# A change to a kernel

A Trainium2 kernel in raw Bass. Each change is traced through the code before it is run; then its result is given, and at the end why.

## The inputs

From the reference program:

~~~python
kernel_name = 'mk_adj_preln_d2_adj_r2_d8d229'
~~~

The reference program's inputs, by name, type and shape:

~~~text
x: float32 [3327, 256]
adj: float32 [3327, 3327]
L0_gnn_W: float32 [256, 256]
L0_gnn_b: float32 [256]
L1_gnn_W1: float32 [256, 64]
L1_gnn_W2: float32 [64, 64]
L1_gnn_W3: float32 [256, 64]
L1_gnn_U1: float32 [2, 256, 256]
L1_gnn_U2: float32 [2, 256, 256]
L1_gnn_U3: float32 [2, 256, 256]
L1_gnn_gamma: float32 [256]
L1_gnn_beta: float32 [256]
~~~

## The kernel

This version passes the check below. Parts that the changes do not touch are left out, as marked.

~~~python
import math
import numpy as np
import concourse.bass as bass
from concourse import mybir
class Idx:
    def __init__(self, g, off, base=0, unroll=2):
        self.g, self.off, self.base, self.unroll = g, off, base, unroll
        self.static = isinstance(g, int)
        self.t = unroll * g + off
        self.n = unroll * g + (off + base)
        self.slot = off % 2
        self.third = off % 3
        self.use = unroll // 2 * g + (off + base) // 2
# ... lines 14 to 16 left out
    def inside(self, tiles):
        return not self.static or 0 <= self.t < tiles
# ... lines 19 to 21 left out
def gnn_program(nc, x, adj, W, b, W1, W2, W3, U1, U2, U3, gamma, beta, out):
    f32, f16, i32 = mybir.dt.float32, mybir.dt.float16, mybir.dt.int32
    ALU, ACT, AX = mybir.AluOpType, mybir.ActivationFunctionType, mybir.AxisListType
    P = 128
    N, D = x.shape
    DA = W2.shape[0]
    KD = D // P
    T = -(-N // P)
    NP = T * P
    LAST = N - (T - 1) * P
    EPS = 1e-5
    SCALE = 1024.0
    NUCLEUS = 0.9
# ... lines 35 to 38 left out
    TCH = [(c, min(7, T - c)) for c in range(0, T, 7)]
    HCH = [(c, min(8, T - c)) for c in range(0, T, 8)]
    NT, NH = len(TCH), len(HCH)
    TAKES = [(q, 0, 2, w) for q, (c, w) in enumerate(LCH[:-1])] + [(len(LCH) - 1, 0, 1, LCH[-1][1]), (len(LCH) - 1, 1, 1, N - HW - LCH[-1][0])]
    NL, NM = len(TAKES), 2 * len(LCH)
    RANGE = math.log(N / (1 - NUCLEUS)) + 0.01
# ... lines 45 to 51 stand in the diff
    SORTED = (32, 64)
    WSUB = (N + 1) // 4
    MARGIN = 0.65
    MOVES = []
    for rough, fine in zip(ROUGH, BISECTIONS):
        half = RANGE / 2 ** (rough + 1) + (MARGIN if rough else 0.0)
# ... lines 58 to 76 stand in the diff
    FEW_ROUNDS = 8
    ALL_ROUNDS = -(-N // 8)
    LOOKS = 2
    BIG = 2.0 ** 40
    TAKE = 6
# ... lines 82 to 89 left out
    def sb(name, shape, dt):
        return nc.alloc_sbuf_tensor(name, shape, dt)
    sem_names = {}
    def sem(name):
        if name not in sem_names:
            sem_names[name] = nc.alloc_semaphore(name)
        return sem_names[name]
    def sem2(name):
        return [sem(f"{name}_{u}") for u in range(2)]
# ... lines 99 to 101 left out
    at = [sb(f"at{u}", [P, T, P], f16) for u in range(2)]
    pb_all = sb("pb_all", [P, 3 * NP], f32)
    pb = [pb_all[:, u * NP:(u + 1) * NP] for u in range(3)]
    below = sb("below", [P, N + 8], f32)
    junk_v = sb("junk_v", [P, NP], f16)
    junk_a = sb("junk_a", [P, NP], f16)
# ... lines 108 to 116 left out
    ident16 = sb("ident16", [P, P], f16)
# ... lines 118 to 160 left out
    qo = sb("qo", [DA, P], f32)
    negmax = [sb(f"negmax{u}", [P, 1], f32) for u in range(3)]
# ... lines 163 to 169 stand in the diff
    most = sb("most", [P, 2, KMAX], f32)
    ends = sb("ends", [P, 4], f32)
    lo_t, hi_t, lo_m, hi_m = (ends[:, n:n + 1] for n in range(4))
    lows, highs = ends[:, 1:3], ends[:, 0:4:3]
    lower, upper = ends[:, 0:4:2], ends[:, 1:4:2]
    cur = sb("cur", [P, 2], f32)
    is_lower = sb("is_lower", [P, 1], i32)
    is_upper = sb("is_upper", [P, 1], i32)
    frac = sb("frac", [P, 4], f32)
# ... lines 179 to 181 left out
    top8 = sb("top8", [P, 8], f32)
    take8 = sb("take8", [P, 8], f32)
    run9 = sb("run9", [P, 9], f32)
    run8 = sb("run8", [P, 8], f32)
# ... lines 186 to 197 stand in the diff
    tick = sb("tick", [1, 1 + LOOKS], f32)
    rkept = [sb(f"rkept{u}", [P, 1], f32) for u in range(2)]
    small = junk_v[:, :].bitcast(f32)
    widths = (8 * GMAX,) * 5 + (RMAX, RMAX + 1, RMAX, RMAX, GMAX, 2 * NL)
    starts = [sum(widths[:k]) for k in range(len(widths))]
    ones_r, cand, rest, same, rank, top, run, taken, left, full, peaks = (small[:, a:a + w] for a, w in zip(starts, widths))
# ... lines 204 to 212 left out
    class Chain:
        def __init__(self, eng, name, base=0):
            self.eng, self.sem, self.base, self.count = eng, sem(name), base, 0
        def link(self, ins, hold=False):
            self.count += 1
            ins.then_inc(self.sem, 1)
            self.eng.wait_ge(self.sem, self.base + self.count)
            if hold:
                nc.vector.memset(tick[:, 0:1], 0.0)
        def add(self, ins):
            self.count += 1
            ins.then_inc(self.sem, 1)
        def wait(self):
            self.eng.wait_ge(self.sem, self.base + self.count)
        def all_done(self):
            self.eng.wait_ge(self.sem, self.base + self.count)
            nc.vector.memset(tick[:, 0:1], 0.0)
    def inverse_deviation(dve, call, name, base, scale, t0, t1):
        ch = Chain(dve, name, base=base)
        ts = slice(t0, t1)
        ch.link(nc.vector.tensor_scalar(ve[:, ts], mv[:, ts, 1], EPS, None, ALU.add))
        dve.sem_inc(sem("ln_var"), 1)
# ... lines 235 to 242 left out
        ch = inverse_deviation(dve, call, "ln_chain", 7 * call, scale, 0, T)
# ... lines 244 to 249 left out
    def sweep(eng, first, loop_from, groups, last, body, base=0, unroll=2):
# ... lines 251 to 270 left out
    with nc.Block() as block:
        @block.sync
        def _(sp):
# ... lines 274 to 306 left out
        def _(pool):
# ... lines 308 to 422 left out
        def _(pe):
# ... lines 424 to 434 left out
            def body(i):
# ... lines 436 to 462 left out
                if k.inside(T):
# ... lines 464 to 466 left out
                    for c in range(KD):
                        last = nc.tensor.matmul(bank[5][:, 0:D], zt[:, c, :], w_sb[:, c, :], start=(c == 0), stop=(c == KD - 1))
# ... lines 469 to 471 left out
    with nc.Block() as block:
        @block.sync
        def _(sp):
# ... lines 475 to 487 left out
        def _(dve):
# ... lines 489 to 532 left out
        def _(pool):
# ... lines 534 to 539 left out
        def _(act):
            layernorm_sqrt(act, 1)
            act.wait_ge(sem("ln_ready"), 2)
            def turned(g):
# ... lines 544 to 547 left out
                for c in range(KD):
                    nc.scalar.activation(xT[g % 2][:, c, 0:n], bank[2 * (g % 2) + c][:, 0:n], ACT.Copy).then_inc(sem("XT"), 1)
# ... lines 550 to 557 left out
        def _(pe):
            def turn(g):
# ... lines 560 to 563 left out
                for c in range(KD):
                    for t in range(n):
                        last = nc.tensor.transpose(bank[2 * (g % 2) + c][:, t * P:(t + 1) * P], xa[:, t0 + t, c * P:(c + 1) * P], ident[:, :])
                last.then_inc(sem("XT_psum"), 1)
            turn(0)
            for g, (t0, n) in enumerate(GROUPS):
# ... lines 570 to 575 left out
                for q, w in enumerate((wq_sb, w3_sb)):
                    for c in range(KD):
                        last = nc.tensor.matmul(bank[4 + 2 * (g % 2) + q][0:DA, 0:n * P], w[:, c, :], xT[g % 2][:, c, 0:n * P],
                                                start=(c == 0), stop=(c == KD - 1))
                last.then_inc(sem("qk_psum"), 1)
    def diffusion_step(s):
        first = s == 0
        AB, EARLY, SUB = ACT_BISECTIONS[s], EARLY_BISECTIONS[s], ROUGH[s]
        G, R = SEGMENTS[s], SORTED[s]
        def S(name):
# ... lines 586 to 591 stand in the diff
        def after(eng, name, i, per=1, more=0):
            if not i.static or i.n > 0:
                eng.wait_ge(S(name), per * i.n + more)
# ... lines 595 to 598 left out
        with nc.Block() as block:
            @block.sync
            def _(sp):
                def body(i):
                    j, k = i + 1, i + -1
                    if j.inside(T):
                        after(sp, "sx_psum", j + -1)
                        sp.dma_start(at[j.slot][:, :, :].rearrange("p t c -> p (t c)"), adjT_d[dyn(j)])\
                            .then_inc(S2("at_loaded")[j.slot], 16)
# ... lines 608 to 664 left out
            def _(pool):
                if first:
                    for v in pb:
                        nc.gpsimd.memset(v[:, N:NP], 0.0).then_inc(S("p_pad"), 1)
                def spread(i):
                    pool.wait_ge(S2("sx_lo")[i.slot], sums_copied(i))
                    after(pool, "fbT_psum", i + -1)
                    for n, dst in enumerate((xf_sb, xb_sb)):
                        nc.gpsimd.tensor_tensor(dst[i.slot][:, :], t_hi[:, n, :], t256[i.slot][:, n, :], ALU.add).then_inc(S2("xfb")[i.slot], 1)
                def add_z(k):
# ... lines 675 to 690 stand in the diff
                            .then_inc(S2("fb_lo")[k.slot], 1)
                        nc.gpsimd.tensor_tensor(fb_sb[:, 3 * D:4 * D], xk_sb[:, :], fb_sb[:, 2 * D:3 * D], ALU.subtract)\
                            .then_inc(S2("fb_lo")[k.slot], 1)
                    if not first and i.inside(T):
# ... lines 695 to 700 stand in the diff
                    pool.wait_ge(sem("x1_in"), 16)
                    for t in range(T):
                        nc.gpsimd.tensor_tensor(x1_in[:, t, :], x1_in[:, t, :], beta_bc, ALU.add).then_inc(sem("x1_beta"), 1)
# ... lines 704 to 774 stand in the diff
                        nc.scalar.activation(qo[:, :], bank[7][0:DA, D:D + P], ACT.Copy)
                        nc.scalar.activation(key_tiles(1, q.t, 1), bank[7][0:DA, D + P:D + 2 * P], ACT.Copy)\
                            .then_inc(S("qk_done"), 1)
                    for c, (t0, n) in enumerate(TCH):
                        if k.inside(T):
# ... lines 780 to 782 left out
                            nc.scalar.activation(pt[sl][:, 0:n * P], pt_ps[sl][:, 0:n * P], ACT.Copy).then_inc(S2("pt")[sl], 1)
                        if first and c == 1 and (k + -1).inside(T):
                            queries_keys(k + -1)
                        if not first and c == 1 and (k + -1).inside(T):
                            y = k + -1
                            act.wait_ge(S("z_psum"), y.n + 1)
# ... lines 789 to 796 stand in the diff
                        if first:
# ... lines 798 to 806 stand in the diff
                        nc.scalar.activation(zt[:, 0:4, :].rearrange("p k c -> p (k c)"), bank[7][:, :], ACT.Copy,
# ... lines 808 to 814 stand in the diff
                            for n, sc in enumerate((rinv, cinv)):
                                nc.scalar.activation(t256[i.slot][:, n, :], bank[5][:, D:2 * D], ACT.Copy, scale=sc[:, i.t, :])\
# ... lines 817 to 824 left out
                    if first and k.inside(T):
# ... lines 826 to 828 left out
                        nc.scalar.activation(fb[:, 0:D], xf_sb[k.slot][:, :], ACT.Copy).then_inc(S2("fb_hi")[k.slot], 1)
                        act.wait_ge(S2("fb_lo")[1 - k.slot], 2 * (k + 1).use)
# ... lines 831 to 837 stand in the diff
                if not first:
                    layernorm_sqrt(act, 3, T - 2, T)
            @block.vector
            def _(dve):
                K = 2 + BISECTIONS[s]
                W8 = (N + 1) // G
                aim = AIM[s]
                if first:
                    nc.vector.memset(ones8[:, :], 1.0)
                    nc.vector.memset(ones_r[:, :], 1.0)
                    for u in range(3):
# ... lines 849 to 859 stand in the diff
                    dve.wait_ge(S("search_consts"), 1)
                def search(i):
# ... lines 862 to 871 stand in the diff
                    AB = ACT_BISECTIONS[s]
                    if i.static and i.t == 0:
                        AB = FIRST_BISECTIONS[s]
                    for e in range(AB, BISECTIONS[s]):
                        if e < ACT_BISECTIONS[s]:
                            ch = Chain(dve, "step_fill", base=sum(fill.values()))
                        else:
                            ch = main
                        ch.link(nc.vector.scalar_tensor_tensor(out=below[:, 0:N], in0=p, scalar=th[:, 2 + e:3 + e], in1=p,
                                                               op0=ALU.is_ge, op1=ALU.mult, accum_out=ms[:, 2 + e:3 + e]))
# ... lines 882 to 888 stand in the diff
                            fill[s, e] = ch.count
# ... lines 890 to 906 stand in the diff
                                                               op0=ALU.mult, op1=ALU.mult))
                        ch.link(nc.vector.tensor_tensor(to, hi_t, frac[:, 3:4], ALU.subtract))
                    bracket(K)
                    if first:
                        spread(i + -1)
                        add_z(i + -2)
                    for v in range(VERIFIED[s]):
# ... lines 914 to 921 stand in the diff
                    if not VERIFIED[s]:
                        towards(cur[:, 0:1])
                        cut = cur[:, 0:1]
                    ch.link(nc.vector.scalar_tensor_tensor(out=below[:, 0:N], in0=p, scalar=cut, in1=p,
                                                           op0=ALU.is_lt, op1=ALU.mult, accum_out=below_sum[:, :]))
# ... lines 927 to 941 left out
                    C, q = 8 * G, cand[:, 0:8 * G]
                    by_segment = [v[:, 0:C].rearrange("p (g e) -> p g e", e=8)[:, :, 7] for v in (cand, same, rank)]
# ... lines 944 to 952 stand in the diff
                    ch.link(nc.vector.tensor_reduce(left_max[:, :], left[:, 0:R], AX.X, ALU.max))
                    dve.wait_ge(S2("xo")[i.slot], i.use)
                    nc.vector.reciprocal(rkept[i.slot][:, :], run9[:, 0:1])
# ... lines 956 to 979 left out
                    dve.sem_inc(S("unsettled"), 1)
# ... lines 981 to 983 left out
                    else:
                        for g in [*range(LATE_SEGMENTS, G), *range(LATE_SEGMENTS)]:
# ... lines 986 to 989 left out
                            elif g < LATE_SEGMENTS:
                                ch.add(ins)
                        answer(i, 1)
                        ch.all_done()
                        ch.add(nc.vector.tensor_tensor(p[:, 0:LATE], p[:, 0:LATE], below[:, 0:LATE], ALU.subtract))
# ... lines 995 to 1010 stand in the diff
                def look(i, n):
                    dve.wait_ge(S("any_un"), LOOKS * i.n + n)
                    nc.vector.memset(tick[:, n:n + 1], 0.0)
                    return dve.value_load(any_un[0:1, n - 1:n].bitcast(i32))
                def spread(i):
# ... lines 1016 to 1020 left out
                    for n, (dst, sc) in enumerate(((xf_sb, rinv), (xb_sb, cinv))):
                        nc.vector.scalar_tensor_tensor(out=dst[i.slot][:, :], in0=bank[5][:, 0:D],
                                                       scalar=sc[:, i.t, :], in1=t256[i.slot][:, n, :],
                                                       op0=ALU.mult, op1=ALU.add).then_inc(S2("xfb")[i.slot], 1)
                def add_z(k):
                    if not k.inside(T):
                        return
                    if first:
# ... lines 1029 to 1031 left out
                        nc.vector.tensor_tensor(y_sb[k.slot][:, :], bank[7][:, 0:D], xa[:, k.t, :], ALU.add).then_inc(S2("y_done")[k.slot], 1)
# ... lines 1033 to 1035 left out
                def take_logits(j, c0, c1):
# ... lines 1037 to 1041 left out
                    for c in range(c0, c1):
# ... lines 1043 to 1046 left out
                        nc.vector.tensor_scalar(halves_of_p[:, h:h + n, a:a + w], halves_of_bank[:, h:h + n, 0:w], 1.0, -3.0e38,
                                                ALU.mult, ALU.max, accum_out=mine[:, c:c + 1]).then_inc(S("logits_free"), 1)
                    if c1 < NL:
# ... lines 1050 to 1063 stand in the diff
                            dve.wait_ge(S("kept_late"), i.t + 1)
                        c2 = Chain(dve, "step_settle_1", base=5 * i.n)
                        c2.link(nc.vector.tensor_tensor(p, p, d, ALU.max))
                        c2.link(nc.vector.scalar_tensor_tensor(out=d, in0=p, scalar=hi_t, in1=p,
# ... lines 1068 to 1079 stand in the diff
                        c2.link(nc.vector.reciprocal(rkept[i.slot][:, :], run9[:, 0:1]), hold=True)
                        assert c2.count == 5, c2.count
                    with dve.Else():
                        dve.sem_inc(S("any_un"), 1)
                        dve.sem_inc(S("settle_1"), 5)
                        dve.sem_inc(S("settle_2"), TAKE * FEW_ROUNDS)
                        dve.sem_inc(S("settle_3"), TAKE * ALL_ROUNDS)
                        dve.sem_inc(S("unsettled"), 1)
                    dve.sem_inc(S("masked"), 1)
                def finish(t0, t1):
                    ch = Chain(dve, "aggregate", base=t0)
                    for t in range(t0, t1):
                        ch.add(nc.vector.bn_aggr(mv[:, t, :], stats[:, t, :]))
                    ch.wait()
                    inverse_deviation(dve, 3 if t0 else 2, "out_chain", 6 if t0 else 0, 1.0, t0, t1)
                    dve.wait_ge(sem("scale_in"), 32)
                    for h, (u0, n) in enumerate(OUT_GROUPS if t0 == 0 else [(t0, t1 - t0)]):
                        if t0 == 0:
                            dve.wait_ge(sem("y_in"), 16 * len(OUT_GROUPS))
                        for t in range(u0, u0 + n):
                            y = y_sb[t % 2][:, :] if t0 else yall[:, t, :]
                            nc.vector.scalar_tensor_tensor(out=yall[:, t, :], in0=y, scalar=mv[:, t, 0:1], in1=gamma_bc,
                                                           op0=ALU.subtract, op1=ALU.mult).then_inc(sem("out_scaled"), 1)
                        dve.wait_ge(sem("out_scaled"), u0 + n)
                        dve.wait_ge(sem("x1_beta"), u0 + n)
                        for t in range(u0, u0 + n):
                            nc.vector.scalar_tensor_tensor(out=yall[:, t, :], in0=yall[:, t, :], scalar=ly[:, t, :], in1=x1_in[:, t, :],
                                                           op0=ALU.mult, op1=ALU.add).then_inc(sem("out_done"), 1)
# ... lines 1108 to 1124 left out
            def _(pe):
                def logits(j):
                    pe.wait_ge(S2("q_loaded")[j.slot], 32 * (j.use + 1))
                    before, k = j + -1, j + -3
                    for c, (c0, w) in enumerate(LCH):
                        if c >= 2:
                            pe.wait_ge(S("logits_free"), NL * j.n + c - 1)
                        else:
                            if before.inside(T):
                                pe.wait_ge(S("logits_free"), NL * before.n + (3, NL)[c])
# ... lines 1135 to 1141 left out
                def count_flags(i, n):
                    pe.wait_ge(S("unsettled"), LOOKS * i.n + n + 1)
                    nc.tensor.matmul(bank[0][0:1, n:n + 1], unsettled[:, :], ones8[:, 0:1], start=True, stop=True)\
                        .then_inc(S("any_psum"), 1)
                def body(i):
                    k, m = i + -1, i + 2
                    if k.inside(T):
# ... lines 1149 to 1153 left out
                        pe.wait_ge(S("search"), links[s] * (k.t + 1) + sum(links[q] for q in range(s)) * T)
                        pe.wait_ge(S("p_pad"), 3)
                        def transposes(c):
# ... lines 1157 to 1161 left out
                            for t in range(n):
                                last = nc.tensor.transpose(pt_ps[sl][:, t * P:(t + 1) * P], p[:, (t0 + t) * P:(t0 + t + 1) * P], ident[:, :])
                            last.then_inc(S2("pt_psum")[sl], 1)
                        def product(c):
# ... lines 1166 to 1168 left out
                            for t in range(n):
                                last = nc.tensor.matmul(bank[4][:, 0:D], pt[sl][:, t * P:(t + 1) * P], xa[:, t0 + t, :],
# ... lines 1171 to 1183 left out
                    if k.inside(T):
# ... lines 1185 to 1191 left out
                        for n, src in enumerate((xf_sb, xb_sb)):
                            for c in range(KD):
                                q = n * KD + c
                                last = nc.tensor.transpose(bank[7][:, q * P:(q + 1) * P], src[k.slot][:, c * P:(c + 1) * P], ident[:, :])
# ... lines 1196 to 1198 left out
                        for c in range(KD):
                            last = nc.tensor.transpose(bank[4][:, D + c * P:D + (c + 1) * P], xo_sb[k.slot][:, c * P:(c + 1) * P], ident[:, :])
# ... lines 1201 to 1232 left out
def kernel(**inputs):
# ... lines 1234 to 1239 left out
    for name in _INS:
        a = _np.ascontiguousarray(inputs[name])
        arrays[f"in_{name}_dram"] = a
        args.append(nc.dram_tensor(f"in_{name}_dram", a.shape, _mybir.dt.from_np(a.dtype), kind="ExternalInput").ap())
# ... lines 1244 to 1247 left out
~~~

## The check

Each version is built for the chip and then run in the instruction-level simulator with its race detector on. The run must end, and the outputs must be finite and agree with the reference within bounds. A version can fail by a data race, a semaphore race, a deadlock, NaN or inf, wrong values, a read of memory that it has not written, or a refusal by the build. The simulator fills memory that was never written with NaN and refuses most reads of bytes that still belong to an earlier tile.

## Change 1, to the kernel above

~~~diff
--- before.py
+++ after.py
@@ -45,7 +45,7 @@
     ROUGH = (0, 2)
     BISECTIONS = (5, 3)
     ACT_BISECTIONS = (3, 3)
-    EARLY_BISECTIONS = (1, 2)
+    EARLY_BISECTIONS = (0, 2)
     AIM = (12.0, 12.0)
     VERIFIED = (0, 2)
     SEGMENTS = (8, 16)
@@ -58,19 +58,10 @@
         MOVES.append([RANGE / 2 ** (e + 2) for e in range(rough)] + [half / 2 ** (e + 1) for e in range(fine)])
     GMAX, RMAX = max(SEGMENTS), max(SORTED)
     KMAX = 2 + max(b + v for b, v in zip(BISECTIONS, VERIFIED)) + 1
-    MOST = max(ACT_BISECTIONS)
-    def halves(rough, fine):
-        ends = [0, 3 if rough else 2]
-        for e in range(rough + fine):
-            tail = 4 if e < rough else 5
-            more = 0 if e == rough + fine - 1 else 2 if e < rough - 1 else 3
-            for n in (2 if e < rough else 1, tail + more):
-                ends.append(ends[-1] + n)
-        return ends
     FIRST_BISECTIONS = (1, 0)
-    HALVES = [halves(r, f) for r, f in zip(ROUGH, ACT_BISECTIONS)]
-    FIRST_HALVES = [halves(r, f) for r, f in zip(ROUGH, FIRST_BISECTIONS)]
-    ACT_LINKS = [h[-1] for h in HALVES]
+    LEVELS = [[r + f] + [r + a] * (T - 1) for r, f, a in zip(ROUGH, FIRST_BISECTIONS, ACT_BISECTIONS)]
+    def levels_before(q, t):
+        return sum(LEVELS[v][w] for v in range(q + 1) for w in range(t % 3, T if v < q else t, 3))
     fill = {}
     LATE_SEGMENTS = SEGMENTS[1] // 2
     LATE = LATE_SEGMENTS * ((N + 1) // SEGMENTS[1])
@@ -163,7 +154,7 @@
     points = [sb(f"points{u}", [P, 2, KMAX], f32) for u in range(3)]
     thr = [v[:, 0, :] for v in points]
     mass = [v[:, 1, :] for v in points]
-    target = sb("target", [P, 1], f32)
+    targets = [sb(f"target{u}", [P, 1], f32) for u in range(3)]
     nucleus_pad = sb("nucleus_pad", [P, 1], f32)
     factor = sb("factor", [P, 1], f32)
     least = sb("least", [P, 2, KMAX], f32)
@@ -186,12 +177,8 @@
     took = sb("took", [P, 1], f32)
     left_max = sb("left_max", [P, 1], f32)
     below_sum = sb("below_sum", [P, 1], f32)
-    log_t = [sb(f"log_t{u}", [P, MOST + max(ROUGH) + 1], f32) for u in range(3)]
     rough_t = [sb(f"rough_t{u}", [P, max(ROUGH)], f32) for u in range(3)]
-    rough_n = [sb(f"rough_n{u}", [P, max(ROUGH)], f32) for u in range(3)]
-    minus_t = [sb(f"minus_t{u}", [P, MOST], f32) for u in range(3)]
-    n_t = [sb(f"n_t{u}", [P, MOST], f32) for u in range(3)]
-    over = [sb(f"over{u}", [P, 6], f32) for u in range(3)]
+    over = [sb(f"over{u}", [P, 8], f32) for u in range(3)]
     unsettled = sb("unsettled", [P, 1], f32)
     none = sb("none", [P, 1], f32)
     any_un = sb("any_un", [P, LOOKS], f32)
@@ -586,6 +573,8 @@
             return sem(f"step_{name}")
         def S2(name):
             return sem2(f"step_{name}")
+        def S3(name):
+            return [sem(f"step_{name}_{u}") for u in range(3)]
         def step_sweep(eng, body):
             for i in range(-2, T + 2):
                 body(Idx(0, i, s * T, 6))
@@ -675,16 +664,55 @@
                     pool.wait_ge(S("z_copy"), k.t + 1)
                     pool.wait_ge(S2("y_loaded")[k.slot], 16 * (k.use_here + 1))
                     nc.gpsimd.tensor_tensor(y_sb[k.slot][:, :], z_sb, y_sb[k.slot][:, :], ALU.add).then_inc(S("y_sum"), 1)
+                def goal(j):
+                    u = j.third
+                    pool.wait_ge(S("exp"), j.n + 1)
+                    share = nucleus_pad[:, :] if j.t == T - 1 else NUCLEUS
+                    nc.gpsimd.tensor_scalar(targets[u][:, :], mass[u][:, 0:1], share, None, ALU.mult)
+                    nc.gpsimd.tensor_scalar(over[u][:, 5:6], mass[u][:, 0:1], (NUCLEUS - 1.0) * WSUB / N, None, ALU.mult)
+                    ch.link(nc.gpsimd.tensor_scalar(over[u][:, 6:7], mass[u][:, 0:1], NUCLEUS - 1.0, None, ALU.mult))
+                def level(j, e):
+                    if not j.inside(T) or e >= LEVELS[s][j.t]:
+                        return
+                    u, last, f = j.third, e == LEVELS[s][j.t] - 1, e - SUB
+                    if e == 0:
+                        goal(j)
+                    o = over[u]
+                    t = rough_t[u][:, e:e + 1] if f < 0 else thr[u][:, 2 + f:3 + f]
+                    to = rough_t[u][:, e + 1:e + 2] if f < -1 else thr[u][:, 3 + f:4 + f]
+                    up, down = math.exp(MOVES[s][e]), math.exp(-MOVES[s][e])
+                    w, enough = (WSUB, o[:, 5:6]) if f < 0 else (N, o[:, 6:7])
+                    pool.wait_ge(S3("sums")[u], levels_before(s, j.t) + e + 1)
+                    ch.link(nc.gpsimd.tensor_scalar(o[:, 2:3], o[:, 1:2], float(w), t, ALU.add, ALU.mult))
+                    ch.link(nc.gpsimd.tensor_scalar(o[:, 3:4], o[:, 2:3], -0.5, o[:, 0:1], ALU.mult, ALU.add))
+                    if f + 1 < BISECTIONS[s]:
+                        ch.link(nc.gpsimd.tensor_scalar(o[:, 4:5], o[:, 3:4], enough, up - down, ALU.is_ge, ALU.mult))
+                        nc.gpsimd.tensor_scalar(to, o[:, 4:5], down, t, ALU.add, ALU.mult).then_inc(S3("point")[u], 1)
+                    else:
+                        pool.sem_inc(S3("point")[u], 1)
+                    if f >= 0:
+                        m = nc.gpsimd.tensor_tensor(mass[u][:, 2 + f:3 + f], o[:, 3:4], mass[u][:, 0:1], ALU.add)
+                        if last:
+                            m.then_inc(S("p_ready"), 1)
+                    elif last:
+                        pool.wait_ge(S3("point")[u], levels_before(s, j.t) + e + 1)
+                        pool.sem_inc(S("p_ready"), 1)
+                pool.wait_ge(S("search_consts"), 1)
+                ch = Chain(pool, f"step_levels_{s}")
                 def body(i):
-                    j, k = i + 1, i + -1
+                    j, k, m = i + 1, i + -1, i + 2
                     if not first and k.inside(T):
                         spread(k)
                     if not first and (i + -2).inside(T):
                         add_z(i + -2)
-                    if j.inside(T):
-                        pool.wait_ge(S2("at_loaded")[j.slot], 16 * (j.use + 1))
-                        nc.gpsimd.tensor_tensor(at[j.slot][:, j.t, :], at[j.slot][:, j.t, :], ident16[:, :], ALU.add)\
-                            .then_inc(S2("st_ready")[j.slot], 1)
+                    if i.inside(T):
+                        pool.wait_ge(S2("at_loaded")[i.slot], 16 * (i.use + 1))
+                        nc.gpsimd.tensor_tensor(at[i.slot][:, i.t, :], at[i.slot][:, i.t, :], ident16[:, :], ALU.add)\
+                            .then_inc(S2("st_ready")[i.slot], 1)
+                    for e in range(EARLY, SUB + ACT_BISECTIONS[s]):
+                        level(j, e)
+                    if not first:
+                        level(m, 0)
                     if first and k.inside(T):
                         pool.wait_ge(S2("fb_hi")[k.slot], 3 * (k.use + 1))
                         nc.gpsimd.tensor_tensor(fb_sb[:, D:2 * D], xf_sb[k.slot][:, :], fb_sb[:, 0:D], ALU.subtract)\
@@ -695,6 +723,8 @@
                         pool.wait_ge(S("below_late"), i.t + 1)
                         late = pb[i.third][:, LATE:N]
                         nc.gpsimd.tensor_tensor(late, late, below[:, LATE:N], ALU.subtract).then_inc(S("kept_late"), 1)
+                    if not first:
+                        level(m, 1)
                 step_sweep(pool, body)
                 if not first:
                     pool.wait_ge(sem("scale_in"), 32)
@@ -704,71 +734,38 @@
             @block.scalar
             def _(act):
                 act.wait_ge(S("search_consts"), 1)
-                def bisect(j, n):
+                relus = Chain(act, "step_relu_sum", base=sum(sum(LEVELS[q]) for q in range(s)))
+                signs = {}
+                def exponentials(j):
                     u = j.third
-                    p, o, ln = pb[u][:, 0:N], over[u], log_t[u]
-                    ch = Chain(act, "step_bisect", base=ACT_LINKS[s] * j.t + ACT_LINKS[0] * T * s)
-                    AB, ends = ACT_BISECTIONS[s], HALVES[s]
-                    if j.static and j.t == 0:
-                        AB, ends = FIRST_BISECTIONS[s], FIRST_HALVES[s]
-                        if n > 2 * (SUB + AB):
-                            return
-                    ch.count = ends[n]
-                    e = (n - 1) // 2
-                    f, part = e - SUB, p[:, 0:WSUB]
+                    p = pb[u][:, 0:N]
+                    act.wait_ge(S("negmax"), j.n + 1)
+                    nc.scalar.activation(p, p, ACT.Exp, bias=negmax[u][:, :], accum_out=mass[u][:, 0:1]).then_inc(S("exp"), 1)
+                def sums(j, n):
+                    e, second = n // 2, n % 2
+                    if e >= LEVELS[s][j.t]:
+                        return
+                    u = j.third
+                    w = WSUB if e < SUB else N
+                    t = rough_t[u][:, e:e + 1] if e < SUB else thr[u][:, 2 + e - SUB:3 + e - SUB]
+                    before = levels_before(s, j.t)
                     if n == 0:
-                        act.wait_ge(S("negmax"), j.n + 1)
-                        ch.link(nc.scalar.activation(p, p, ACT.Exp, bias=negmax[u][:, :], accum_out=mass[u][:, 0:1]))
-                        if SUB:
-                            ch.add(nc.scalar.activation(o[:, 5:6], mass[u][:, 0:1], ACT.Copy, scale=1.0 - NUCLEUS))
-                        ch.link(nc.scalar.activation(o[:, 4:5], mass[u][:, 0:1], ACT.Copy, scale=-NUCLEUS))
-                    elif n % 2 == 1 and f < 0:
-                        ch.link(nc.scalar.activation(junk_a[:, 0:WSUB], part, ACT.Relu, scale=-1.0, bias=rough_t[u][:, e:e + 1],
-                                                     accum_out=o[:, 0:1]))
-                        ch.add(nc.scalar.activation(o[:, 2:3], o[:, 0:1], ACT.Identity, scale=N / WSUB, bias=o[:, 5:6]))
-                    elif n % 2 == 1:
-                        ch.link(nc.scalar.activation(junk_a[:, 0:N], p, ACT.Relu, bias=minus_t[u][:, f:f + 1], accum_out=o[:, 0:1]))
+                        act.wait_ge(S("exp"), j.n + 1)
+                    elif not second:
+                        act.wait_ge(S3("point")[u], before + e)
+                    if not second:
+                        if signs:
+                            act.wait_ge(signs["sem"], signs["count"])
+                        nc.scalar.activation(junk_a[:, 0:w], pb[u][:, 0:w], ACT.Relu, scale=-1.0, bias=t, accum_out=over[u][:, 0:1])\
+                            .then_inc(S("relu_sum"), 1)
                     else:
-                        if f < 0:
-                            t, q = rough_t[u][:, e:e + 1], rough_n[u][:, e:e + 1]
-                            ch.link(nc.scalar.activation(junk_a[:, 0:WSUB], part, ACT.Sign, scale=-1.0, bias=t, accum_out=o[:, 1:2]))
-                            ch.link(nc.scalar.activation(o[:, 1:2], o[:, 1:2], ACT.Identity, scale=t, bias=q))
-                            ch.link(nc.scalar.activation(o[:, 3:4], o[:, 1:2], ACT.Sign, scale=-0.5 * N / WSUB, bias=o[:, 2:3]))
-                        else:
-                            m = mass[u][:, 2 + f:3 + f]
-                            ch.link(nc.scalar.activation(junk_a[:, 0:N], p, ACT.Sign, bias=minus_t[u][:, f:f + 1], accum_out=o[:, 1:2]))
-                            ch.link(nc.scalar.activation(o[:, 2:3], o[:, 1:2], ACT.Identity, scale=thr[u][:, 2 + f:3 + f], bias=n_t[u][:, f:f + 1]))
-                            ch.link(nc.scalar.activation(m, o[:, 2:3], ACT.Identity, scale=0.5, bias=o[:, 0:1]))
-                            ch.link(nc.scalar.activation(o[:, 3:4], m, ACT.Sign, bias=o[:, 4:5]))
-                        g = f + 1
-                        if g < AB:
-                            ch.add(nc.scalar.activation(ln[:, e + 1:e + 2], o[:, 3:4], ACT.Identity, scale=MOVES[s][e], bias=ln[:, e:e + 1]))
-                        nt = thr[u][:, 2 + g:3 + g] if g >= 0 else rough_t[u][:, e + 1:e + 2]
-                        ch.link(nc.scalar.activation(nt, o[:, 3:4], ACT.Exp, scale=MOVES[s][e], bias=ln[:, e:e + 1]))
-                        if g < 0:
-                            ch.link(nc.scalar.activation(rough_n[u][:, e + 1:e + 2], nt, ACT.Copy, scale=float(WSUB)))
-                        elif g < AB:
-                            ch.add(nc.scalar.activation(minus_t[u][:, g:g + 1], nt, ACT.Copy, scale=-1.0))
-                            ch.link(nc.scalar.activation(n_t[u][:, g:g + 1], nt, ACT.Copy, scale=float(N)))
-                        else:
-                            if ends[-1] < ACT_LINKS[s]:
-                                act.sem_inc(S("bisect"), ACT_LINKS[s] - ends[-1])
-                            act.sem_inc(S("p_ready"), 1)
-                    assert ch.count == ends[n + 1], (s, n, ch.count, ends)
+                        relus.count += 1
+                        relus.wait()
+                        nc.scalar.activation(junk_a[:, 0:w], pb[u][:, 0:w], ACT.Sign, scale=-1.0, bias=t, accum_out=over[u][:, 1:2])\
+                            .then_inc(S3("sums")[u], 1)
+                        signs.update({"sem": S3("sums")[u], "count": before + e + 1})
                 def body(i):
                     j, k, m = i + 1, i + -1, i + 2
-                    late = list(range(2 * EARLY + 1, 2 * (SUB + AB) + 1))
-                    soon = list(range(1, 2 * EARLY + 1))
-                    def finish(n):
-                        if j.inside(T):
-                            for q in late[:n]:
-                                bisect(j, q)
-                        del late[:n]
-                    def begin(n):
-                        if m.inside(T):
-                            for q in soon[:n]:
-                                bisect(m, q)
-                        del soon[:n]
                     def queries_keys(q):
                         act.wait_ge(S("z_psum"), q.n + 1)
                         act.wait_ge(S("qo_stored"), 16 * q.n)
@@ -789,8 +786,11 @@
                             if not y.static or y.t > 0:
                                 act.wait_ge(S("y_sum"), y.t)
                             nc.scalar.activation(z_sb, bank[7][:, 0:D], ACT.Copy).then_inc(S("z_copy"), 1)
-                        if c > 0:
-                            finish(1)
+                        if (0 if first else 1) <= c < NT - 1 and j.inside(T):
+                            sums(j, 2 * EARLY + c - (0 if first else 1))
+                    if j.inside(T):
+                        for n in range(3, 4) if first else range(6, 8):
+                            sums(j, n)
                     if k.inside(T):
                         sl, use = k.ring(NT, NT - 1)
                         act.wait_ge(S2("pt_used")[sl], use + 1)
@@ -798,9 +798,11 @@
                             act.wait_ge(S2("xo_stored")[k.slot], 16 * k.use)
                         nc.scalar.activation(xo_sb[k.slot][:, :], bank[4][:, 0:D], ACT.Copy, scale=rkept[k.slot][:, :])\
                             .then_inc(S2("xo")[k.slot], 1)
-                    finish(len(late))
+                    if j.inside(T):
+                        for n in range(4, 6) if first else range(8, 10):
+                            sums(j, n)
                     if m.inside(T):
-                        bisect(m, 0)
+                        exponentials(m)
                     if k.inside(T):
                         act.wait_ge(S("fbT_psum"), k.n + 1)
                         act.wait_ge(S("z_psum"), k.n)
@@ -808,7 +810,9 @@
                                              scale=(1.0 / SCALE if first else 1.0)).then_inc(S("fbT"), 1)
                         act.wait_ge(S("xoT_psum"), k.n + 1)
                         nc.scalar.activation(zt[:, 4:6, :].rearrange("p k c -> p (k c)"), bank[4][:, D:2 * D], ACT.Copy).then_inc(S("xoT"), 1)
-                    begin(2)
+                    if not first and m.inside(T):
+                        for n in range(0, 2):
+                            sums(m, n)
                     if i.inside(T):
                         act.wait_ge(S("sx_psum"), i.n + 1)
                         if first:
@@ -831,7 +835,9 @@
                         nc.scalar.activation(xk_sb[:, :], xb_sb[k.slot][:, :], ACT.Copy, scale=kappa[:, :]).then_inc(S2("fb_hi")[k.slot], 1)
                         act.wait_ge(S2("fb_hi")[k.slot], 3 * k.use + 2)
                         nc.scalar.activation(fb[:, 2 * D:3 * D], xk_sb[:, :], ACT.Copy).then_inc(S2("fb_hi")[k.slot], 1)
-                    begin(len(soon))
+                    if not first and m.inside(T):
+                        for n in range(2, 4):
+                            sums(m, n)
                     if not first and i.static and i.t == T - 1:
                         layernorm_sqrt(act, 2, 0, T - 2)
                 step_sweep(act, body)
@@ -849,11 +855,7 @@
                         for c, v in ((0, math.exp(-RANGE)), (1, 1.0 + 1e-6), (2, math.exp(-RANGE / 2))):
                             nc.vector.memset(thr[u][:, c:c + 1], v)
                         nc.vector.memset(mass[u][:, 1:2], 0.0)
-                        nc.vector.memset(log_t[u][:, 0:1], -RANGE / 2)
-                        nc.vector.memset(minus_t[u][:, 0:1], -math.exp(-RANGE / 2))
-                        nc.vector.memset(n_t[u][:, 0:1], N * math.exp(-RANGE / 2))
                         nc.vector.memset(rough_t[u][:, 0:1], math.exp(-RANGE / 2))
-                        nc.vector.memset(rough_n[u][:, 0:1], WSUB * math.exp(-RANGE / 2))
                     nc.vector.tensor_scalar(nucleus_pad[:, :], padone[:, :], 0.5 / N - NUCLEUS, NUCLEUS, ALU.mult, ALU.add)
                     last = nc.vector.memset(below[:, N:N + 8], 0.0)
                     last.then_inc(S("search_consts"), 1)
@@ -862,10 +864,7 @@
                     p, th, ms = pb[i.third][:, 0:N], thr[i.third], mass[i.third]
                     ch = Chain(dve, "step_search", base=i.t * links.get(s, 0) + sum(links[q] for q in range(s)) * T)
                     dve.wait_ge(S("p_ready"), i.n + 1)
-                    if i.static and i.t == T - 1:
-                        ch.link(nc.vector.tensor_scalar(target[:, :], ms[:, 0:1], nucleus_pad[:, :], None, ALU.mult))
-                    else:
-                        ch.link(nc.vector.tensor_scalar(target[:, :], ms[:, 0:1], NUCLEUS, None, ALU.mult))
+                    tg = targets[i.third][:, :]
                     if not first and not (i.static and i.t == 0):
                         dve.wait_ge(S("kept_late"), i.t)
                     main = ch
@@ -882,7 +881,7 @@
                         if e < BISECTIONS[s] - 1:
                             d = MOVES[s][SUB + e]
                             up, down = math.exp(d), math.exp(-d)
-                            ch.link(nc.vector.tensor_scalar(factor[:, :], ms[:, 2 + e:3 + e], target[:, :], up - down, ALU.is_ge, ALU.mult))
+                            ch.link(nc.vector.tensor_scalar(factor[:, :], ms[:, 2 + e:3 + e], tg, up - down, ALU.is_ge, ALU.mult))
                             ch.link(nc.vector.scalar_tensor_tensor(out=th[:, 3 + e:4 + e], in0=factor[:, :], scalar=down,
                                                                    in1=th[:, 2 + e:3 + e], op0=ALU.add, op1=ALU.mult))
                         if e < ACT_BISECTIONS[s]:
@@ -890,17 +889,17 @@
                     ch = main
                     def bracket(K):
                         t, m = th[:, 0:K], ms[:, 0:K]
-                        nc.vector.tensor_scalar(least[:, 0, 0:K], m, target[:, :], BIG, ALU.is_ge, ALU.mult)
-                        nc.vector.tensor_scalar(least[:, 1, 0:K], m, target[:, :], BIG, ALU.is_lt, ALU.mult)
-                        nc.vector.scalar_tensor_tensor(out=most[:, 0, 0:K], in0=m, scalar=target[:, :], in1=t, op0=ALU.is_ge, op1=ALU.mult)
-                        ch.link(nc.vector.scalar_tensor_tensor(out=most[:, 1, 0:K], in0=m, scalar=target[:, :], in1=m, op0=ALU.is_lt, op1=ALU.mult))
+                        nc.vector.tensor_scalar(least[:, 0, 0:K], m, tg, BIG, ALU.is_ge, ALU.mult)
+                        nc.vector.tensor_scalar(least[:, 1, 0:K], m, tg, BIG, ALU.is_lt, ALU.mult)
+                        nc.vector.scalar_tensor_tensor(out=most[:, 0, 0:K], in0=m, scalar=tg, in1=t, op0=ALU.is_ge, op1=ALU.mult)
+                        ch.link(nc.vector.scalar_tensor_tensor(out=most[:, 1, 0:K], in0=m, scalar=tg, in1=m, op0=ALU.is_lt, op1=ALU.mult))
                         nc.vector.tensor_reduce(highs, most[:, :, 0:K], AX.X, ALU.max)
                         ch.link(nc.vector.tensor_tensor(least[:, :, 0:K], least[:, :, 0:K], points[i.third][:, :, 0:K], ALU.max))
                         ch.link(nc.vector.tensor_reduce(lows, least[:, :, 0:K], AX.X, ALU.min))
                     def towards(to):
                         nc.vector.tensor_tensor(frac[:, 0:1], lo_m, hi_m, ALU.subtract)
                         nc.vector.tensor_tensor(frac[:, 2:3], hi_t, lo_t, ALU.subtract)
-                        ch.link(nc.vector.scalar_tensor_tensor(out=frac[:, 1:2], in0=hi_t, scalar=-aim, in1=target[:, :], op0=ALU.mult, op1=ALU.add))
+                        ch.link(nc.vector.scalar_tensor_tensor(out=frac[:, 1:2], in0=hi_t, scalar=-aim, in1=tg, op0=ALU.mult, op1=ALU.add))
                         nc.vector.reciprocal(frac[:, 0:1], frac[:, 0:1])
                         ch.link(nc.vector.tensor_scalar(frac[:, 1:2], frac[:, 1:2], hi_m, 0.0, ALU.subtract, ALU.max))
                         ch.link(nc.vector.scalar_tensor_tensor(out=frac[:, 3:4], in0=frac[:, 1:2], scalar=frac[:, 0:1], in1=frac[:, 2:3],
@@ -914,8 +913,8 @@
                         towards(cur[:, 0:1])
                         ch.link(nc.vector.scalar_tensor_tensor(out=below[:, 0:N], in0=p, scalar=cur[:, 0:1], in1=p,
                                                                op0=ALU.is_ge, op1=ALU.mult, accum_out=cur[:, 1:2]))
-                        nc.vector.tensor_scalar(is_lower[:, :], cur[:, 1:2], target[:, :], None, ALU.is_ge)
-                        ch.link(nc.vector.tensor_scalar(is_upper[:, :], cur[:, 1:2], target[:, :], None, ALU.is_lt), hold=True)
+                        nc.vector.tensor_scalar(is_lower[:, :], cur[:, 1:2], tg, None, ALU.is_ge)
+                        ch.link(nc.vector.tensor_scalar(is_upper[:, :], cur[:, 1:2], tg, None, ALU.is_lt), hold=True)
                         nc.vector.copy_predicated(lower, is_lower[:, :].to_broadcast([P, 2]), cur[:, :])
                         ch.link(nc.vector.copy_predicated(upper, is_upper[:, :].to_broadcast([P, 2]), cur[:, :]))
                     cut = hi_t
@@ -944,9 +943,9 @@
                     if first:
                         nc.vector.tensor_reduce(flaw[:, :], by_segment[0], AX.X, ALU.max)
                     ch.link(nc.vector.tensor_tensor_scan(run[:, 1:R + 1], ones_r[:, 0:R], top[:, 0:R], run[:, 0:1], ALU.mult, ALU.add))
-                    nc.vector.scalar_tensor_tensor(out=taken[:, 0:R], in0=run[:, 0:R], scalar=target[:, :], in1=top[:, 0:R],
+                    nc.vector.scalar_tensor_tensor(out=taken[:, 0:R], in0=run[:, 0:R], scalar=tg, in1=top[:, 0:R],
                                                    op0=ALU.is_lt, op1=ALU.mult, accum_out=took[:, :])
-                    ch.link(nc.vector.scalar_tensor_tensor(out=left[:, 0:R], in0=run[:, 0:R], scalar=target[:, :], in1=top[:, 0:R],
+                    ch.link(nc.vector.scalar_tensor_tensor(out=left[:, 0:R], in0=run[:, 0:R], scalar=tg, in1=top[:, 0:R],
                                                            op0=ALU.is_ge, op1=ALU.mult))
                     nc.vector.tensor_scalar(none[:, :], took[:, :], 0.0, None, ALU.is_le)
                     nc.vector.tensor_tensor(run9[:, 0:1], run[:, 0:1], took[:, :], ALU.add)
@@ -995,16 +994,16 @@
                     links.setdefault(s, ch.count)
                     assert ch.count == links[s], (ch.count, links[s])
                     return ch
-                def take(ch):
+                def take(ch, tg):
                     ch.link(nc.vector.tensor_tensor_scan(run9[:, 1:9], ones8[:, :], top8[:, :], run9[:, 0:1], ALU.mult, ALU.add))
-                    ch.link(nc.vector.scalar_tensor_tensor(out=take8[:, :], in0=run9[:, 0:8], scalar=target[:, :], in1=top8[:, :],
+                    ch.link(nc.vector.scalar_tensor_tensor(out=take8[:, :], in0=run9[:, 0:8], scalar=tg, in1=top8[:, :],
                                                            op0=ALU.is_lt, op1=ALU.mult, accum_out=took[:, :]))
                 def add_taken(ch):
                     ch.link(nc.vector.tensor_tensor(run9[:, 0:1], run9[:, 0:1], took[:, :], ALU.add))
                 def remove(ch):
                     ch.link(nc.vector.match_replace(below[:, :], take8[:, :], below[:, :], 0.0), hold=True)
-                def is_unsettled(ch):
-                    ch.link(nc.vector.tensor_scalar(unsettled[:, :], run9[:, 0:1], target[:, :], None, ALU.is_lt), hold=True)
+                def is_unsettled(ch, tg):
+                    ch.link(nc.vector.tensor_scalar(unsettled[:, :], run9[:, 0:1], tg, None, ALU.is_lt), hold=True)
                 def answer(i, n):
                     dve.wait_ge(S("any_psum"), LOOKS * i.n + n)
                     nc.vector.tensor_copy(any_un[0:1, n - 1:n], bank[0][0:1, n - 1:n]).then_inc(S("any_un"), 1)
@@ -1050,14 +1049,14 @@
                         return
                     dve.wait_ge(S("logits_free"), NL * (j.n + 1))
                     nc.vector.tensor_reduce(negmax[j.third][:, :], mine, AX.X, ALU.max, negate=True).then_inc(S("negmax"), 1)
-                def a_round(ch):
+                def a_round(ch, tg):
                     ch.link(nc.vector.max(top8[:, :], below[:, :]))
-                    take(ch)
+                    take(ch, tg)
                     add_taken(ch)
-                    is_unsettled(ch)
+                    is_unsettled(ch, tg)
                     remove(ch)
                 def settle(i, ch):
-                    p, d = pb[i.third][:, 0:N], below[:, 0:N]
+                    p, d, tg = pb[i.third][:, 0:N], below[:, 0:N], targets[i.third][:, :]
                     with dve.If(look(i, 1) > 0):
                         ch.wait()
                         if not first:
@@ -1068,12 +1067,12 @@
                                                                op0=ALU.is_lt, op1=ALU.mult, accum_out=below_sum[:, :]))
                         c2.link(nc.vector.tensor_tensor(run9[:, 0:1], mass[i.third][:, 0:1], below_sum[:, :], ALU.subtract), hold=True)
                         with dve.Fori(0, FEW_ROUNDS) as g:
-                            a_round(Chain(dve, "step_settle_2", base=TAKE * FEW_ROUNDS * i.n + TAKE * g))
+                            a_round(Chain(dve, "step_settle_2", base=TAKE * FEW_ROUNDS * i.n + TAKE * g), tg)
                         dve.sem_inc(S("unsettled"), 1)
                         answer(i, 2)
                         with dve.If(look(i, 2) > 0):
                             with dve.Fori(0, ALL_ROUNDS) as g:
-                                a_round(Chain(dve, "step_settle_3", base=TAKE * ALL_ROUNDS * i.n + TAKE * g))
+                                a_round(Chain(dve, "step_settle_3", base=TAKE * ALL_ROUNDS * i.n + TAKE * g), tg)
                         with dve.Else():
                             dve.sem_inc(S("settle_3"), TAKE * ALL_ROUNDS)
                         c2.link(nc.vector.tensor_tensor(p, p, d, ALU.subtract), hold=True)
~~~

### Trace

1. The diff in order.
- `EARLY_BISECTIONS` becomes (0, 2). `LEVELS` and `levels_before` replace `HALVES`, `FIRST_HALVES` and `ACT_LINKS`.
- `target` becomes three `targets`. `log_t`, `rough_n`, `minus_t` and `n_t` go. `over` widens to 8 columns. `S3` names three semaphores.
- Pool gains `goal`, `level` and the chain `step_levels_{s}`. Its diagonal add moves from tile j to tile i.
- Act's `bisect` becomes `exponentials` and `sums`, with semaphores `exp`, `relu_sum`, `sums` and `point`.
- DVE loses the memsets of the removed tensors and the target link. `tg` is read instead in search and settle.

2. Level counts. Act issues n = 0..5 in step 0: c = 0, 1, 2, then 3, then 4 and 5. That fits NT = 4 and `LEVELS[0]` = [1, 3, 3, ...]. In step 1 it issues n = 0..3 for m, then 4 and 5 at c = 1, 2, then 6, 7 and 8, 9. That makes five levels, and `LEVELS[1]` = [2, 5, 5, ...]. Pool runs e = 0..2 for j in step 0, and in step 1 e = 2..4 for j and e = 0, 1 for m. Both engines keep the order j then m.

3. Semaphore values. For step 0, u = 0: tile 0 has before = 0 and one level, so `sums[0]` reaches 1. Tile 3 has before = 1 and waits 2, 3, 4. Tile 6 has before = 4. In step 1 `levels_before` adds all step-0 tiles of the same residue. `third` is `off % 3`, without the base, so the residue is `t % 3`. The third is right in both steps. `relu_sum` counts one per Relu from a base of all step-0 levels, in Act's issue order. Each matches.

4. Does every level raise `point` exactly once? `if f + 1 < BISECTIONS[s]` does so on the write of `to`, else by `sem_inc`. The else case is step 1 with f = 2 only. Earlier increments were already awaited by Act before the `sums` that Pool has waited for, so the increment has no competing one. `p_ready` rises once per tile: by `m.then_inc` for f >= 0, and by `sem_inc` for step 1, tile 0, after a wait on `point` for `before + 2`. That closes the counts.

5. Arithmetic. Relu gives the sum of t - p below t; Sign gives below minus above. `(o1 + w) * t` is twice t times the count below, and `-0.5 * that + o0` is minus the mass below. Adding `mass[:, 0:1]` gives the mass at or above t. The test against `(NUCLEUS - 1) * mass` is the same question, scaled by WSUB/N for the rough part. The next point is t times `up` or `down`, the form DVE already uses. For e = 1 in step 1, f = -1 and `to` is column 2 of `thr`, which the next level or DVE reads. `MOVES[1]` has 5 entries and e reaches 4. Indices are inside.

6. Are Pool's small operands ordered? `o[:, 2:3]`, `3:4` and `4:5` each pass through `ch.link`. `to` is read in the next level after a wait on `sums`, which Act posts after waiting on `point`. Relu of level e + 1 overwrites `over[:, 0:1]` only after that `point`, and Pool's link on `o[:, 3:4]` precedes it. The two unlinked writes in `goal` and the write of `to` before `p_ready` rest on one FIFO. The Trainium skill calls GPSIMD strict FIFO per Q7 core, and warns of reads in partitions owned by another core. Here every read stays in its own partition, and the later instruction completes only when all eight cores have finished it. DVE therefore finds `thr` column 3 written after tile 0's `p_ready`.

7. Can `goal(j)` overwrite `targets[u]` while DVE still uses tile j - 3? `goal` waits for `exp`, whose activation waits for `negmax` of j. That comes from DVE after taking logits into the same `pb` third, which tile j - 3 needed until its settling was over. The chain closes for `targets`, `mass`, `thr` and `over`. Constants come first written before `search_consts`, which Pool awaits; `nucleus_pad` precedes that memset on DVE. `rough_t` keeps its column 0 memset.

8. `junk_a`. Sign waits for its Relu through `relus.wait()`, and the next Relu waits for the last Sign through `signs`. The dictionary starts empty in step 1, after the block end.

9. Removed DVE link. `links` is recomputed from `ch.count`, and PE is traced after DVE, so `links[s] * (k.t + 1)` follows. Every search loses exactly one link, tile 0 included.

10. The moved diagonal add. SP loads `at[j.slot]` in body i after the sx of i - 1, so tile i is loaded in body i - 1. Pool adds to it in body i. In step 1 that follows `add_z(i - 2)`, which needs Act's `z_copy` at c = 1 of the same body. Would PE want sx of i before its transposes of k? The printed PE body opens with the k transposes. The sx must lie outside that block, since it is also needed when k is outside, so after it. Act's `z_copy` stands before `sums` at c = 1. No cycle appears in the printed lines.

11. Could the new waits on Pool close a ring in step 1? `level(m, 0)` stands before `kept_late` of i. It needs `exp` of m, so `negmax` of m from DVE, and Act's `fbT_psum` of k. DVE waits for `kept_late` of i only in the settling branch (`i.t + 1`) or at search of i + 1. If that branch were taken before the logits of m, or, with the branch taken, PE's second `count_flags` of i stood before the fbT transposes of k, a ring would exist. DVE's body order and that place on PE are left out. `level(m, 1)` was placed after `kept_late`, and its sums need Act past `sx_psum` of i, whose diagonal add Pool has already posted.

12. Legality and space. All new Pool operands are f32 in SBUF with [P, 1] scalars; PSUM is not touched. SBUF use shrinks or stays near. Roughly ten semaphore names are added against one removed.

13. Weighing. No certain fault follows from the printed lines. The remaining doubt is the `kept_late` ring in the settling branch and hidden placement on PE. The riskiest new access is DVE's read of `thr` and `targets` under Pool's writes. `p_ready` closes it in one direction, and `negmax` to `exp` in the other. A pass is expected.

Verdict before the run: it passes the check (chance of passing: 73 in 100).

### Result

The version passed the check.

## Why change 1 passed

A near version deadlocked:

~~~text
DeadlockException: Deadlock detected!
simulate(): machine quiescent with 16 timeline(s) still parked — deadlock:
  Core 0: ACT waits for an instruction of its own.
  The program has branches, so an instruction said to be still to come may never run.
  Core 0: ACT is stuck at I-15666 (Activation, kernel.py:764): step_relu_sum (Sem197) is 78 and must be >= 79. AC
~~~

From that version to this one:

~~~diff
--- before.py
+++ after.py
@@ -787,5 +787,5 @@
                                 act.wait_ge(S("y_sum"), y.t)
                             nc.scalar.activation(z_sb, bank[7][:, 0:D], ACT.Copy).then_inc(S("z_copy"), 1)
-                        if c < NT - 1 and j.inside(T):
+                        if (0 if first else 1) <= c < NT - 1 and j.inside(T):
                             sums(j, 2 * EARLY + c - (0 if first else 1))
                     if j.inside(T):
~~~

The easiest place to break is the hand-dealt order of half levels on Act. In `sums`, an even n issues a Relu, while an odd n adds one to `relus.count` and waits. Each n must therefore be issued exactly once per tile, and each Relu before its Sign.

In step 1, n = 0..3 are issued for m in the preceding body. With `EARLY` = 2, `sums(j, 2 * EARLY + c - 1)` gives n = 4 and 5 at c = 1 and 2, and 6..9 follow. The guard `(0 if first else 1) <= c` keeps c = 0 out of step 1. Step 0 uses c = 0, 1, 2 for n = 0, 1, 2.

The near version lacked that lower bound, so c = 0 issued n = 3 a second time. The message fits the first tile. A base of 76, which is 1 + 3 * 25 for T = 26, plus its two Relus gives 78. The repeated odd half raises the count to 79 with no Relu behind it, and Act, the only engine that posts `relu_sum`, is stuck in front of its own later work. T = 26 is inferred from the message, and it makes NT = 4.

The deciding rule comes from the code: one wait target per posted Relu. The message confirms it.

On a chip. No chip run of this version is shown, and a pass in the simulator leaves that open.

The trace in hindsight. The forecast was right. Step 2 decided it: it listed n = 0..9 in step 1, each once, and step 3 matched `relu_sum` to Act's order. 

Step 2 took NT = 4 without deriving it; the near version's 78 and 79 support it through T = 26. Steps 7, 10 and 11 rested partly on left-out DVE or PE body order. The pass settles the `kept_late` doubt of step 11 only for the simulated inputs and the branches they take. Step 13 named the `thr` and `targets` access as riskiest, while the near run shows the c = 0 guard was the more fragile spot.

To carry over. When work is dealt over loop slots by an index formula and each odd half advances a wait count, list the indices issued per tile in every variant, and check that none repeats and that each wait has its own earlier increment.
